# Backward aggregation: one column of two supertiles in each round of twelve is fetched row by row from the SP and Activation queues instead of the Pool gather

A Trainium2 kernel in raw Bass, reviewed for correctness before it was run.

## The reference

~~~python
import numpy as np
import jax
import jax.numpy as jnp
def _softmax(x, axis=-1):
    return jax.nn.softmax(x, axis=axis)
def _gelu(x):
    return jax.nn.gelu(x, approximate=True)
def _silu(x):
    return jax.nn.silu(x)
def _sigmoid(x):
    return jax.nn.sigmoid(x)
def _layernorm(x, axis=-1, eps=1e-05):
    m = jnp.mean(x, axis=axis, keepdims=True)
    v = jnp.var(x, axis=axis, keepdims=True)
    return (x - m) / jnp.sqrt(v + eps)
def _scatter_add(tgt, idx, src, axis=0):
    return tgt.at[idx].add(src)
def _segment_sum(src, seg, n):
    return jax.ops.segment_sum(src, seg, n)
kernel_name = 'mk_gnn_preln_d2_gnn_r16_192b42'
def setup_inputs(seed: int=0):
    np.random.seed(seed)
    _w = jnp.asarray
    def _rec_inputs():
        import jax
        import jax.numpy as jnp
        _gk = jax.random.key(seed)
        x = -0.0006008 + 1.001 * jax.random.normal(jax.random.fold_in(_gk, 1), (3125, 256), jnp.float32)
        src = jax.random.randint(jax.random.fold_in(_gk, 2), (100000,), 0, 3125, jnp.int32)
        dst = jnp.minimum((3125 * jax.random.uniform(jax.random.fold_in(_gk, 3), (100000,)) ** 2.0).astype(jnp.int32), 49999)
        _o = jnp.argsort(dst, stable=True)
        src = src[_o]
        dst = dst[_o]
        edge_attr_64 = 0.000312547 + 1.00004 * jax.random.normal(jax.random.fold_in(_gk, 12), (100000, 64), jnp.float32)
        edge_type_16 = jax.random.randint(jax.random.fold_in(_gk, 14), (100000,), 0, 16, jnp.int32)
        return (x, src, dst, edge_attr_64, edge_type_16)
    x, src, dst, edge_attr_64, edge_type_16 = _rec_inputs()
    def _L0_gnn_setup():
        import jax, jax.numpy as jnp
        import numpy as np
        N, E, H, DE = (625, 15625, 256, 64)
        EPS = 1e-05
        def _lin_init(k, fan_in, shape):
            s = 1.0 / np.sqrt(fan_in)
            return jax.random.uniform(k, shape, jnp.float32, -s, s)
        key = jax.random.key(seed)
        ks = jax.random.split(key, 12)
        x = jax.random.normal(ks[0], (N, H), jnp.float32)
        edge_index = jax.random.randint(ks[1], (2, E), 0, N)
        edge_attr = jax.random.normal(ks[2], (E, DE), jnp.float32)
        d_in = H + DE
        W1 = _lin_init(ks[3], d_in, (d_in, H))
        b1 = _lin_init(ks[4], d_in, (H,))
        W2 = _lin_init(ks[5], H, (H, H))
        b2 = _lin_init(ks[6], H, (H,))
        Wg = _lin_init(ks[7], d_in, (d_in, H))
        bg = _lin_init(ks[8], d_in, (H,))
        gamma = jnp.ones((H,), jnp.float32)
        beta = jnp.zeros((H,), jnp.float32)
        return {'x': x, 'edge_index': edge_index, 'edge_attr': edge_attr, 'W1': W1, 'b1': b1, 'W2': W2, 'b2': b2, 'Wg': Wg, 'bg': bg, 'gamma': gamma, 'beta': beta}
    _L0_gnn_all = _L0_gnn_setup()
    _L0_gnn_in = {k: v for k, v in _L0_gnn_all.items() if k in ('W1', 'b1', 'W2', 'b2', 'Wg', 'bg', 'gamma', 'beta')}
    del _L0_gnn_all
    def _L1_gnn_setup():
        import jax, jax.numpy as jnp
        import numpy as np
        from jax.ops import segment_sum
        N_NODES = 625
        N_EDGES = 10000
        IN_FEAT = 256
        OUT_FEAT = 256
        NUM_RELS = 16
        def _inv_degree(idx, n):
            deg = segment_sum(jnp.ones(idx.shape[0], dtype=jnp.float32), idx, num_segments=n)
            return jnp.where(deg > 0, 1.0 / deg, 0.0)
        def _typed_pass(feat, W, bias, src_idx, dst_idx, etypes, norm_per_edge, n):
            proj = jnp.einsum('ni,rio->rno', feat, W)
            m = proj[etypes, src_idx] + bias
            m = m * norm_per_edge[:, None]
            return segment_sum(m, dst_idx, num_segments=n)
        key = jax.random.key(seed)
        ks = jax.random.split(key, 8)
        feat = jax.random.normal(ks[0], (N_NODES, IN_FEAT), dtype=jnp.float32)
        Wf = jax.random.normal(ks[1], (NUM_RELS, IN_FEAT, OUT_FEAT), dtype=jnp.float32)
        Wb = jax.random.normal(ks[2], (NUM_RELS, IN_FEAT, OUT_FEAT), dtype=jnp.float32)
        loop_weight = jax.random.normal(ks[3], (IN_FEAT, OUT_FEAT), dtype=jnp.float32)
        forward_bias = jnp.zeros((OUT_FEAT,), dtype=jnp.float32)
        backward_bias = jnp.zeros((OUT_FEAT,), dtype=jnp.float32)
        self_bias = jnp.zeros((OUT_FEAT,), dtype=jnp.float32)
        src = jax.random.randint(ks[4], (N_EDGES,), 0, N_NODES, dtype=jnp.int32)
        dst = jax.random.randint(ks[5], (N_EDGES,), 0, N_NODES, dtype=jnp.int32)
        etypes = jax.random.randint(ks[6], (N_EDGES,), 0, NUM_RELS, dtype=jnp.int32)
        return {'feat': feat, 'Wf': Wf, 'Wb': Wb, 'loop_weight': loop_weight, 'forward_bias': forward_bias, 'backward_bias': backward_bias, 'self_bias': self_bias, 'src': src, 'dst': dst, 'etypes': etypes, 'use_dis_weight': 0, 'drop_out': 0}
    _L1_gnn_all = _L1_gnn_setup()
    _L1_gnn_in = {k: v for k, v in _L1_gnn_all.items() if k in ('Wf', 'Wb', 'loop_weight', 'forward_bias', 'backward_bias', 'self_bias')}
    del _L1_gnn_all
    return {'x': x, 'src': src, 'dst': dst, 'edge_attr_64': edge_attr_64, 'edge_type_16': edge_type_16, 'L0_gnn_W1': _L0_gnn_in['W1'], 'L0_gnn_b1': _L0_gnn_in['b1'], 'L0_gnn_W2': _L0_gnn_in['W2'], 'L0_gnn_b2': _L0_gnn_in['b2'], 'L0_gnn_Wg': _L0_gnn_in['Wg'], 'L0_gnn_bg': _L0_gnn_in['bg'], 'L0_gnn_gamma': _L0_gnn_in['gamma'], 'L0_gnn_beta': _L0_gnn_in['beta'], 'L1_gnn_Wf': _L1_gnn_in['Wf'], 'L1_gnn_Wb': _L1_gnn_in['Wb'], 'L1_gnn_loop_weight': _L1_gnn_in['loop_weight'], 'L1_gnn_forward_bias': _L1_gnn_in['forward_bias'], 'L1_gnn_backward_bias': _L1_gnn_in['backward_bias'], 'L1_gnn_self_bias': _L1_gnn_in['self_bias']}
def reference(x, src, dst, edge_attr_64, edge_type_16, L0_gnn_W1, L0_gnn_b1, L0_gnn_W2, L0_gnn_b2, L0_gnn_Wg, L0_gnn_bg, L0_gnn_gamma, L0_gnn_beta, L1_gnn_Wf, L1_gnn_Wb, L1_gnn_loop_weight, L1_gnn_forward_bias, L1_gnn_backward_bias, L1_gnn_self_bias):
    import jax
    import jax.numpy as jnp
    def _L0_gnn_ref(x, edge_index, edge_attr, W1, b1, W2, b2, Wg, bg, gamma, beta):
        import jax, jax.numpy as jnp
        import numpy as np
        N, E, H, DE = (625, 15625, 256, 64)
        EPS = 1e-05
        def _lin_init(k, fan_in, shape):
            s = 1.0 / np.sqrt(fan_in)
            return jax.random.uniform(k, shape, jnp.float32, -s, s)
        src, dst = (edge_index[0], edge_index[1])
        ei = jnp.concatenate([x[src], edge_attr], axis=-1)
        core = jnp.maximum(ei @ W1 + b1, 0.0) @ W2 + b2
        gate = jax.nn.sigmoid(ei @ Wg + bg)
        msg = gate * core
        agg = jax.ops.segment_sum(msg, dst, num_segments=x.shape[0])
        out = agg + x
        mu = jnp.mean(out, axis=-1, keepdims=True)
        var = jnp.var(out, axis=-1, keepdims=True)
        out = (out - mu) * jax.lax.rsqrt(var + EPS) * gamma + beta
        return out
    def _L1_gnn_ref(feat, Wf, Wb, loop_weight, forward_bias, backward_bias, self_bias, src, dst, etypes, use_dis_weight, drop_out):
        import jax, jax.numpy as jnp
        import numpy as np
        from jax.ops import segment_sum
        N_NODES = 625
        N_EDGES = 10000
        IN_FEAT = 256
        OUT_FEAT = 256
        NUM_RELS = 16
        def _inv_degree(idx, n):
            deg = segment_sum(jnp.ones(idx.shape[0], dtype=jnp.float32), idx, num_segments=n)
            return jnp.where(deg > 0, 1.0 / deg, 0.0)
        def _typed_pass(feat, W, bias, src_idx, dst_idx, etypes, norm_per_edge, n):
            proj = jnp.einsum('ni,rio->rno', feat, W)
            m = proj[etypes, src_idx] + bias
            m = m * norm_per_edge[:, None]
            return segment_sum(m, dst_idx, num_segments=n)
        n = feat.shape[0]
        norm_f = _inv_degree(dst, n)[dst]
        m_forward = _typed_pass(feat, Wf, forward_bias, src, dst, etypes, norm_f, n)
        norm_b = _inv_degree(src, n)[src]
        m_backward = _typed_pass(feat, Wb, backward_bias, dst, src, etypes, norm_b, n)
        s = feat @ loop_weight
        s = s + s + self_bias
        return s + m_forward + m_backward
    edge_index = jnp.stack([src, dst])
    h = jnp.maximum(_layernorm(x, axis=-1), 0.0)
    x = x + _L0_gnn_ref(h, edge_index, edge_attr_64, L0_gnn_W1, L0_gnn_b1, L0_gnn_W2, L0_gnn_b2, L0_gnn_Wg, L0_gnn_bg, L0_gnn_gamma, L0_gnn_beta)
    h = jnp.maximum(_layernorm(x, axis=-1), 0.0)
    x = x + _L1_gnn_ref(h, L1_gnn_Wf, L1_gnn_Wb, L1_gnn_loop_weight, L1_gnn_forward_bias, L1_gnn_backward_bias, L1_gnn_self_bias, src, dst, edge_type_16, 0, 0)
    return x
_drawn_inputs = setup_inputs
def setup_inputs(seed=0):
    import zlib
    import numpy as np
    out = dict(_drawn_inputs(seed))
    spreads = {'L0_gnn_gamma': (1.0, 0.2),
     'L0_gnn_beta': (0.0, 0.1),
     'L1_gnn_forward_bias': (0.0, 0.8),
     'L1_gnn_backward_bias': (0.0, 0.8),
     'L1_gnn_self_bias': (0.0, 0.8)}
    factors = {'L0_gnn_bg': 6.03}
    for name, (base, spread) in spreads.items():
        noise = np.random.default_rng([zlib.crc32(name.encode()), seed]).standard_normal(out[name].shape)
        drawn = base * np.exp(spread * noise) if base else spread * noise
        out[name] = jnp.asarray(drawn.astype(out[name].dtype))
    for name, factor in factors.items():
        out[name] = (out[name] * factor).astype(out[name].dtype)
    return out
~~~

## The kernel before

This version passed the check below.

Parts that the change does not touch are left out, as marked.

~~~python
import concourse.bass as bass
from concourse import mybir
from contextlib import ExitStack
F32 = mybir.dt.float32
F32R = mybir.dt.float32r
I32 = mybir.dt.int32
ALU = mybir.AluOpType
ACT = mybir.ActivationFunctionType
AX = mybir.AxisListType
RMAX = bass.bass_isa.ReduceOp.max
P = 128
NODES, H, DE, RELS = 3125, 256, 64, 16
EDGES = 100000
NB = -(-NODES // P)
NPAD = NB * P
LAST = NODES - (NB - 1) * P
J = 4
SE = J * P
ST = -(-EDGES // SE)
COLS = ST * J
HK = H // P
AW = H + 2
NQ = RELS
EPS = 1e-5
NW = 12
XA = 10
GB = 5
TS = 4
OB = 6
SI = COLS // 8
S1 = 12
T1 = 2 * SI + NQ // 2 + 1
S2 = SI // 4 + 1
T2 = T1 + 2 * SI + 4
RG = 4
RI = P // RG
RR = COLS // RG
RP = ST // RG
GS = 4
QS = 24
RS = 12
HS = 6
RF = 8
AHEAD = 3
assert ST == GS + QS * NQ // 2 and QS % GS == 0 and QS == NB - 1
assert ST % 2 == 0 and NQ % 2 == 0 and NB % 5 == 0 and (NB - 1) % OB == 0
assert ST % GS == 0 and COLS % RG == 0 and ST % RG == 0 and SI == S1 * (NQ // 2) + 2 == 2 * (S2 + QS)
assert (ST - GS) % RS == 0 and (ST - GS) % (2 * RF) == 0 and 2 * QS % RF == 0
def gnn_program(nc, x, dst_l, src_l, typ_l, ea_t, W1, b1, W2, b2, Wg, bg, gamma, beta,
                Wrel, Wl, fbias, bbias, sbias, out):
    ptab = nc.dram_tensor("ptab", (NPAD, 2 * H), F32, kind="Internal").ap()
    proj = [nc.dram_tensor(f"proj{d}", (RELS * NPAD, H), F32, kind="Internal").ap() for d in range(2)]
    sorted1 = nc.dram_tensor("sorted1", (P, COLS), F32, kind="Internal").ap()
    sorted2 = nc.dram_tensor("sorted2", (P, COLS), F32, kind="Internal").ap()
    ctx = ExitStack()
    with ctx:
        def sb(name, shape, dt=F32):
            return ctx.enter_context(nc.sbuf_tensor(name, shape, dt))
        def pb(name, shape):
            return ctx.enter_context(nc.psum_tensor(name, shape, F32))
        def sem(name):
            return ctx.enter_context(nc.semaphore(name))
        res = sb("res", [P, NB, H])
        acc = sb("acc", [P, NB, AW])
        stats = sb("stats", [P, NB, 6])
        mv = sb("mv", [P, NB, 2])
        rstd = sb("rstd", [P, NB])
# ... lines 68 to 114 left out
        wraw = fa[:, 8192:10240].rearrange("p (a k r f) -> p a k r f", a=2, k=HK, r=2)
        wred = fa[:, 6800:6800 + 2 * ST].rearrange("p (a s) -> p a s", a=2)
        ohf = onehot[:, :, :, :].rearrange("p a j n -> p a (j n)")
        wex = [t.rearrange("p (a s) -> p a s", a=2) for t in (ohf[0:1, 1, 0:2 * ST], fa[0:1, 7624:7624 + 2 * ST])]
        wall = [t.rearrange("p (a s) -> p a s", a=2) for t in (ohf[:, 2, 0:2 * ST], fa[:, 7232:7232 + 2 * ST])]
        hr = sb("hr", [P, 16896], F32R)
        uT = hr[:, 0:4096].rearrange("p (a c h k e) -> p a c h k e", a=2, c=2, h=2, k=HK)
        eas = hr[:, 4096:5120].rearrange("p (a c e) -> p a c e", a=2, c=2)
        HALVES = (slice(0, DE), slice(DE, 2 * DE))
        msg_all = hr[:, 5120:5120 + 4 * J * AW].rearrange("p (a c j f) -> p a c j f", a=2, c=2, j=J)
        msg_counts = hr[:, 5120:5120 + 4 * J * AW].bitcast(F32).rearrange("p (a c j f) -> p a c j f", a=2, c=2, j=J)[:, :, 0, :, H:AW]
        msg = msg_all[:, :, :, :, 0:H]
        onehot0 = hr[:, 9248:9248 + 3 * SE].rearrange("p (a j n) -> p a j n", a=3, j=J)
        hT = hr[:, 0:12800].rearrange("p (c k n) -> p c k n", c=2, k=HK)
        wsp = hr[:, 12800:16896].rearrange("p (a c k f) -> p a c k f", a=2, c=2, k=HK)
        wtops = hr[:, 12800:14848].rearrange("p (c k f) -> p c k f", c=2, k=HK)
        hTt = hr[:, 14848:15872].rearrange("p (a c k n) -> p a c k n", a=2, c=2, k=HK)
        slot_iota, slot_base = srt[:, 0:P].bitcast(I32), srt[:, P:P + NB].bitcast(I32)
        raw2 = hr[:, 0:RS * J * AW].bitcast(F32).rearrange("p (a j f) -> p a j f", a=RS, j=J)
        onehot2 = [fa[:, c:c + 2 * SE].rearrange("p (j n) -> p j n", j=J) for c in (8192, 9216, 4224, 5248, 2064, 3096)]
        further_onehot = fa[:, 6272:6272 + SE].rearrange("p (j n) -> p j n", j=J)
        PARTS = ((1, 0), (0, 1), (0, 0))
        pu = pb("pu", [P, HK, SE])
        pg = pb("pg", [P, J, H])
        pc = pb("pc", [P, J, H])
        pa = pb("pa", [P, 2, SE])
        pslots = [pu[:, 0, :], pu[:, 1, :], pg[:, 0:2, :].rearrange("p j f -> p (j f)"),
                  pg[:, 2:4, :].rearrange("p j f -> p (j f)"), pc[:, 0:2, :].rearrange("p j f -> p (j f)")]
        pair_sums = [pu[:, :, :], pg[:, :, :].rearrange("p (a j) f -> p a (j f)", a=2), pa[:, :, :]]
        further_sums = pc[:, 0:2, :].rearrange("p j f -> p (j f)")
        iota_p, fbias_p = pc[:, 2, :], pc[:, 3, :]
        s_memset = sem("s_memset")
        s_x = [sem(f"s_xin{k}") for k in range(2)]
        s_wt = sem("s_wt")
# ... lines 149 to 185 left out
        s_plan = sem("s_plan")
        s_gath = [[sem(f"s_gath{k}_{h}") for h in range((2, RF, RS)[k])] for k in range(3)]
        s_back = sem("s_back")
        s_ea = [sem(f"s_ea{k}") for k in range(2)]
# ... lines 190 to 192 left out
        s_gsum = sem("s_gsum")
        s_gate = sem("s_gate")
        s_core = sem("s_core")
        s_msg = sem("s_msg")
        s_mhi = sem("s_mhi")
        s_mlo = sem("s_mlo")
        s_oh = [sem(f"s_oh{k}") for k in range(3)]
        s_agg = [sem(f"s_agg{k}") for k in range(3)]
        s_add = [sem(f"s_add{k}") for k in range(3)]
        s_xoh = [sem(f"s_xoh{k}") for k in range(3)]
        s_xadd = [sem(f"s_xadd{k}") for k in range(3)]
        s_ones = sem("s_ones")
        s_xagg = [sem(f"s_xagg{k}") for k in range(3)]
        s_self = sem("s_self")
        s_sb = sem("s_sb")
        s_selfadd = sem("s_selfadd")
        s_zero = [sem(f"s_zero{k}") for k in range(2)]
        s_wrel = [sem(f"s_wrel{k}") for k in range(2)]
        s_proj = sem("s_proj")
        s_pev = [sem(f"s_pev{k}") for k in range(5)]
        s_pst = [sem(f"s_pst{k}") for k in range(5)]
        s_g1 = [sem(f"s_g1_{k}") for k in range(2)]
        s_mean = sem("s_mean")
        s_scale = sem("s_scale")
        s_scaled = sem("s_scaled")
# ... lines 218 to 221 left out
        def past(s, n):
            return not isinstance(s, int) or s >= n
        def group(g):
            return range(GB * g, GB * (g + 1))
        def turned(k, b):
            bank = (pa[:, 0, 0:H], pa[:, 1, 0:H], pc[:, 2, :])[b % (3 if k else 2)]
            return bank.rearrange("p (k n) -> p k n", k=HK)
        def evacuate(eng, copy, q, b):
            n = b % 5
            eng.wait_ge(s_proj, NB * q + b + 1)
            if b >= 5:
                eng.wait_ge(s_pst[n], 16 * (5 * q + b // 5))
            elif past(q, 1):
                eng.wait_ge(s_pst[n], 16 * 5 * q)
            copy(pstage[n].rearrange("p r f -> p (r f)"), pslots[n]).then_inc(s_pev[n], 1)
        def supertiles(eng):
            yield 0, 0, 0
            yield 1, 1, 0
            with eng.Fori(0, ST // 2 - 1) as i:
                yield 2 * i + 2, 0, i + 1
                yield 2 * i + 3, 1, i + 1
        def windows_of(eng, k, s, n):
            _, words = nc.values_load_multi_w_load_instructions(
                win[k][0:1, bass.ds(s, n)], engines=(eng.engine,), min_val=0, max_val=(1 << 24) - 1,
                skip_runtime_bounds_check_because="the program packs them")
            return [(bounded(eng, w & 31), bounded(eng, (w >> 5) & 31), (w >> 10) & 0x3FFF) for w in words]
        def bounded(eng, v):
            return eng.snap(nc.s_assert_within(v, 0, NB - 1, skip_runtime_bounds_check_because="they are blocks' numbers"))
        def quads(eng):
            for n in range(GS):
                yield n, n, 0
            with eng.Fori(1, ST // GS) as i:
                for n in range(GS):
                    yield GS * i + n, n, i
        @block.sync
        def _(sp):
            for c, (b0, b1_) in enumerate(((0, XA), (XA, NB - 1))):
                sp.dma_start(res[:, b0:b1_, :], x[b0 * P:b1_ * P, :].rearrange("(b p) f -> p b f", p=P)).then_inc(s_x[c], 16)
            sp.wait_ge(s_xzero, 1)
            sp.dma_start(res[0:LAST, NB - 1, :], x[(NB - 1) * P:NODES, :]).then_inc(s_xlast, 16)
            for t, a in ((gamma_b, gamma), (beta_b, beta), (sbias_b, sbias), (fbias_b, fbias)):
# ... lines 263 to 268 left out
            for s, par, pair in supertiles(sp):
                if past(s, 2):
                    sp.wait_ge(s_eal, s - 1)
                sp.dma_start(ea[:, par, :], ea_t[bass.ds(s, 1), :, :].rearrange("o d e -> (o d) e")).then_inc(s_ea[par], 16)
            wv = Wrel.rearrange("(q r) (k p) f -> q p k r f", r=2, p=P)
            pv = [proj[d].rearrange("(q r b p) f -> q p b r f", r=2, b=NB, p=P) for d in range(2)]
            def load_weights(q, par):
                for kk in range(HK):
                    sp.dma_start(wraw[:, par, kk, :, :],
                                 wv[bass.ds(q, 1), :, kk, :, :].rearrange("q p r f -> (q p) r f")).then_inc(s_wrel[par], 16)
            def store_projections(q, d):
                for b in range(NB):
                    n = b % 5
                    sp.wait_ge(s_pev[n], 5 * q + b // 5 + 1)
                    sp.dma_start(pv[d][bass.ds(q - d * (NQ // 2), 1), :, b, :, :].rearrange("q p r f -> (q p) r f"),
                                 pstage[n]).then_inc(s_pst[n], 16)
            def relations(i, d, last=False):
                for u in range(2):
                    q = 2 * i + u
# ... lines 288 to 301 left out
            for g in range(RG):
                sp.dma_start(key[g * RI:(g + 1) * RI, :].rearrange("i (k r) -> i k r", r=RR),
                             sorted1.rearrange("(k i) (g r) -> g i k r", i=RI, r=RR)[g]).then_inc(s_in1, 16)
            with sp.Fori(NQ // 4, NQ // 4 + 2) as i:
                relations(i, 1)
            sp.wait_ge(s_sort, T2)
            sp.dma_start(sorted2, srt[:, :]).then_inc(s_out2, 16)
            sp.wait_ge(s_out2, 16)
            for g in range(RG):
                for q in range(P // RI):
                    sp.dma_start(key[q * RI:(q + 1) * RI, g * J * RP:(g + 1) * J * RP].rearrange("i (s j) -> i s j", j=J),
                                 sorted2.rearrange("(g i) (s q j) -> g q i s j", i=RI, q=P // RI, j=J)[g, q]).then_inc(s_back, 16)
            with sp.Fori(NQ // 4 + 2, NQ // 2 - 1) as i:
                relations(i, 1)
            relations(NQ // 2 - 1, 1, last=True)
            for n in range(5):
                sp.wait_ge(s_pst[n], 16 * 5 * NQ)
            for b in range(0, NB - 1, OB):
                sp.wait_ge(s_final, b + OB)
                sp.dma_start(out[b * P:(b + OB) * P, :].rearrange("(b p) f -> p b f", p=P), res[:, b:b + OB, :]).then_inc(s_out, 16)
            sp.wait_ge(s_final, NB)
            sp.dma_start(out[(NB - 1) * P:NODES, :], res[0:LAST, NB - 1, :]).then_inc(s_out, 16)
            sp.wait_ge(s_out, 16 * ((NB - 1) // OB + 1))
        @block.gpsimd
        def _(pool):
            nc.gpsimd.iota(slot_iota, pattern=[[1, P]], base=0, channel_multiplier=0)
            nc.gpsimd.iota(slot_base, pattern=[[P, NB]], base=0, channel_multiplier=0)
            nc.gpsimd.memset(ident[:, :], 0.0).then_inc(s_pool, 1)
            pool.wait_ge(s_pool, 1)
            nc.gpsimd.affine_select(out=ident[:, :], in_=ident[:, :], compare_op=ALU.not_equal, fill=1.0,
                                    base=0, pattern=[[-1, P]], channel_multiplier=1).then_inc(s_memset, 1)
            def reduce_windows(k):
                pool.wait_ge(s_wmm[k], 1)
                nc.gpsimd.partition_all_reduce(wall[k].rearrange("p a s -> p (a s)"),
                                               wred.rearrange("p a s -> p (a s)"), P, RMAX).then_inc(s_wall[k], 1)
            for k in range(3):
                for c, more in ((s_xoh[k], 0), (s_xagg[k], 0), (s_xadd[k], 1)):
                    pool.sem_inc(c, NB + more)
            reduce_windows(0)
            for k in range(TS):
                pool.wait_ge(s_tabst[k], 16 * -(-(NB - k) // TS))
            pool.wait_ge(s_idx, 48)
            nc.gpsimd.tensor_copy(slot[:, 0:2, :].rearrange("p a j -> p (a j)"), src_t[:, 0:2 * J]).then_inc(s_plan, 1)
            pool.wait_ge(s_ready, 1)
            def gather_nodes(s, n):
                if past(s, 2):
                    pool.wait_ge(s_u, s - 1)
                    pool.wait_ge(s_gsum, s - 1)
                pool.wait_ge(s_plan, s if past(s, 2) else 1)
                pool.sem_inc(s_go, 1)
                for j in range(J):
                    if j == J // 2 and past(s, 3):
                        pool.wait_ge(s_msg, s - 2)
                        pool.sem_inc(s_go, 1)
                    pool.indirect_dma_start(pbuf[:, n % 2, j, :], None, ptab[:, :],
                                            bass.IndirectOffsetOnAxis(ap=slot[:, n, j:j + 1], axis=0)
                                            ).then_inc(s_gath[0][n % 2], 16)
                    if not isinstance(s, int) or s + 2 < ST:
                        of = s + 2 if isinstance(s, int) else pool.snap(nc.s_assert_within(s + 2, 0, ST - 1, skip_runtime_bounds_check_because="the last are left out"))
                        last = nc.gpsimd.tensor_copy(slot[:, (n + 2) % GS, j:j + 1], src_t[:, bass.ds(J * of + j, 1)])
                        if j == J - 1:
                            last.then_inc(s_plan, 1)
            for n in range(GS):
                gather_nodes(n, n)
            with pool.Fori(1, ST // GS - 1) as i:
                for n in range(GS):
                    gather_nodes(GS * i + n, n)
            for n in range(GS):
                gather_nodes(ST - GS + n, n)
            pool.wait_ge(s_zero[0], 1)
            def gather_rows(buffer, table, rows, s, landed):
                for j in range(J):
                    pool.indirect_dma_start(buffer[:, j, 0:H], None, table,
                                            bass.IndirectOffsetOnAxis(ap=rows[:, J * s + j:J * s + j + 1], axis=0)
                                            ).then_inc(landed, 16)
            for n in range(5):
                pool.wait_ge(s_pst[n], 16 * 5 * (NQ // 2))
            pool.wait_ge(s_sb, 1)
            for s in range(ST):
                if s >= RF:
                    pool.wait_ge(s_agg[1], s - RF + 2)
                if s == RF - 1:
                    pool.wait_ge(s_self, NB)
                gather_rows(gbuf[s % RF], proj[0][:, :], row_src, s, s_gath[1][s % RF])
            reduce_windows(1)
            for n in range(5):
                pool.wait_ge(s_pst[n], 16 * 5 * NQ)
            for s in range(ST):
                if s >= RS:
                    pool.wait_ge(s_agg[2], s - RS + 2)
                gather_rows(raw2[:, s % RS, :, :], proj[1][:, :], row_dst, s, s_gath[2][s % RS])
        @block.scalar
        def _(act):
            def sqrt_var(k, g, b0, b1_):
                act.wait_ge(s_var[k], g + 1)
                nc.scalar.activation(rstd[:, b0:b1_], mv[:, b0:b1_, 1], ACT.Sqrt, bias=eps_t[:, 0:1]).then_inc(s_std[k], 1)
            def normalise(k, b, src, func):
                if k == 0 and b in (0, XA):
                    act.wait_ge(s_norm[k], 1 + b // XA)
                elif k == 2 and b % GB == 0:
                    act.wait_ge(s_norm[k], b // GB + 1)
                nc.scalar.activation(acc[:, b, 0:H], src[:, b, 0:H], func, bias=nmr[:, b:b + 1],
                                     scale=rstd[:, b:b + 1]).then_inc(s_h[k], 1)
            for n, w in enumerate((W1, Wg)):
                act.dma_start(wtop[:, :, n * H:(n + 1) * H], w[0:H, :].rearrange("(k p) f -> p k f", p=P)).then_inc(s_wt, 16)
            for n, b in enumerate((b1, bg)):
                act.dma_start(brow[:, n * H:(n + 1) * H], b.to_broadcast([P, H])).then_inc(s_wt, 16)
            for t, a in ((dst_i, dst_l), (src_t, src_l), (typ_i, typ_l)):
                act.dma_start(t[:, :], a).then_inc(s_idx, 16)
            for n, w in enumerate((W1, Wg)):
                for h in range(2):
                    act.dma_start(wbraw[h * DE:(h + 1) * DE, n * H:(n + 1) * H], w[H:H + DE, :]).then_inc(s_w, 16)
# ... lines 414 to 469 left out
            def transposed_high(b):
                act.wait_ge(s_tr[1], b + 1)
                nc.scalar.copy(hT[:, 0, :, b * P:(b + 1) * P], turned(1, b)).then_inc(s_hhi, 1)
            def relations(i, next_i):
                for u in range(2):
                    if next_i is True or u == 0:
# ... lines 476 to 503 left out
            for b in range(NB):
                evacuate(act, nc.scalar.copy, 1, b)
            with act.Fori(1, NQ // 4) as i:
                relations(i, True)
            with act.Fori(NQ // 4, NQ // 2 - 1) as i:
                relations(i, True)
            relations(NQ // 2 - 1, False)
            act.wait_ge(s_scale, 1)
            for b in range(NB + 2):
                if b < NB:
                    if b >= 4:
                        act.wait_ge(s_mean, b - 3)
                    nc.scalar.activation(pslots[b % 4][:, 0:H], acc[:, b, 0:H], ACT.Copy, scale=inv[:, b:b + 1]).then_inc(s_scaled, 1)
                if b >= 2:
                    act.wait_ge(s_scaled, b - 1)
                    nc.scalar.copy(acc[:, b - 2, :], iota[:, 0:1].to_broadcast([P, AW])).then_inc(s_zero[1], 1)
        @block.tensor
        def _(pe):
            def transposes(k, b):
                pe.wait_ge(s_h[2 * k], b + 1)
                buffers = 3 if k else 2
                if b >= buffers:
                    pe.wait_ge(s_hT[k], b - buffers + 1)
                for kk in range(HK):
                    last = nc.tensor.transpose(turned(k, b)[:, kk, :], acc[:, b, kk * P:(kk + 1) * P], ident[:, :])
                last.then_inc(s_tr[k], 1)
            def table(b):
                pe.wait_ge(s_hT[0], b + 1)
                if b >= 2:
                    pe.wait_ge(s_tabc, b - 1)
                for n, (a, c) in enumerate(PARTS):
                    for kk in range(HK):
                        last = nc.tensor.matmul(pu[:, b % 2, :], hTt[:, b % 2, a, kk, :], wtops[:, c, kk, :],
                                                start=(n == kk == 0), stop=(n == 2 and kk == HK - 1))
                last.then_inc(s_tab, 1)
            def own(b):
                if b >= 2:
                    pe.wait_ge(s_selfadd, b - 1)
# ... lines 542 to 561 left out
            def edge_products(s, par, pair):
# ... lines 563 to 578 left out
                if past(s, 2):
                    core_bias(s - 1)
                pe.wait_ge(s_gath[0][par], 16 * J * (pair + 1))
                for kk in range(HK):
                    for j in range(J):
# ... lines 584 to 587 left out
            def core(s, par):
# ... lines 589 to 595 left out
                last.then_inc(s_core, 1)
            def products(k, bank, at, parts):
                keys = onehot if k else onehot0
                todo = [(j, rows) for rows in parts for j in range(J)]
# ... lines 600 to 603 left out
                return last
            def sum_edges(k, s, par, rows, arrived, w):
                lo, hi, wx = w
                pe.wait_ge(s_oh[k], s + 1)
# ... lines 608 to 610 left out
                pe.wait_ge(s_xadd[k], wx + lo + 1)
                products(k, par, par, rows).then_inc(s_agg[k], 1)
            def sum_further(k, par, rows, w):
                lo, hi, wx = w
                with pe.If(hi > lo):
                    with pe.Fori(lo + 1, hi + 1) as b:
                        pe.wait_ge(s_xadd[k], wx + b)
                        pe.wait_ge(s_xoh[k], wx + b)
                        products(k, 1 - par, 2, rows).then_inc(s_xagg[k], 1)
            def counted(par):
                return [msg_all[:, par, 0, :, :], msg[:, par, 1, :, :]]
            def sum_messages(s, par, w):
                sum_edges(0, s, par, counted(par), (s_mlo, s + 1), w)
            def sum_messages_further(par, w):
                sum_further(0, par, counted(par), w)
            def sum_projections(k, s, n, rnd, w):
                sum_edges(k, s, n % 2, [gbuf[n]], (s_gath[k][n], 16 * J * (rnd + 1)), w)
                sum_further(k, n % 2, [gbuf[n]], w)
            def sum_backward(s, n, rnd, w):
                lo, hi, wx = w
                def products2(out, keys):
                    for j in range(J):
                        last = nc.tensor.matmul(out[:, 0:AW], keys[:, j, :], raw2[:, n, j, :], start=(j == 0), stop=(j == J - 1))
                    return last
                pe.wait_ge(s_oh[2], s + 1)
                pe.wait_ge(s_gath[2][n], 16 * J * (rnd + 1))
                if past(s, 3):
                    pe.wait_ge(s_add[2], s - 2)
                for c in range(2):
                    last = products2(pair_sums[n % 3][:, c, :], onehot2[n % HS][:, :, c * P:(c + 1) * P])
                last.then_inc(s_agg[2], 1)
                with pe.If(hi > lo + 1):
                    with pe.Fori(lo + 2, hi + 1) as b:
                        pe.wait_ge(s_xadd[2], wx + b)
                        pe.wait_ge(s_xoh[2], wx + b)
                        products2(further_sums, further_onehot).then_inc(s_xagg[2], 1)
            edge_products(0, 0, 0)
            edge_products(1, 1, 0)
            pe.wait_ge(s_split, 1)
            core_bias(0)
            core(0, 0)
            pe.wait_ge(s_win[0], 1)
            def l0_pair(i, first=False):
                w = ([None] if first else []) + windows_of(pe, 0, 2 * i - 3 + first, 3 - first)
                for u in range(2):
                    edge_products(2 * i + u, u, i)
# ... lines 657 to 704 left out
            for n, w in enumerate(windows_of(pe, 0, 0, GS)):
                sum_projections(1, n, n, 0, w)
            with pe.Fori(0, NQ // 4) as i:
                for u in range(2):
                    q = 2 * i + NQ // 2 + u
# ... lines 710 to 712 left out
                    for m in range(QS):
                        if m + AHEAD < NB:
                            project(q, u, m + AHEAD, 1)
                        t = QS * u + m
                        if m % GS == 0:
                            w = windows_of(pe, 0, 2 * QS * i + GS + t, GS)
                        sum_projections(1, 2 * QS * i + GS + t, (GS + t) % RF, 2 * QS // RF * i + (GS + t) // RF, w[m % GS])
            pe.wait_ge(s_win[1], 1)
            w4 = windows_of(pe, 1, 0, GS)
            pe.wait_ge(s_ones, 1)
            for n, w in enumerate(w4):
                sum_backward(n, n, 0, w)
            with pe.Fori(0, (ST - GS) // RS) as i:
                for m, w in enumerate(windows_of(pe, 1, RS * i + GS, RS)):
                    sum_backward(RS * i + GS + m, (GS + m) % RS, i + (GS + m) // RS, w)
        @block.vector
        def _(dve):
            n_link = [0]
            def link(ins):
                n_link[0] += 1
                ins.then_inc(s_dve, 1)
                dve.wait_ge(s_dve, n_link[0])
            def ln_statistics(k, src, b0, b1_):
                for b in range(b0, b1_):
                    last = nc.vector.bn_stats(stats[:, b, :], src[:, b, 0:H])
                link(last)
                for b in range(b0, b1_):
# ... lines 740 to 761 left out
            def window_extremes(k, blk):
                v = blk.rearrange("p (s j) -> p s j", j=J)
                nc.vector.tensor_reduce(wred[:, 0, :], v, AX.X, ALU.max)
                link(nc.vector.tensor_reduce(wred[:, 1, :], v, AX.X, ALU.min))
                nc.vector.tensor_scalar(wred[:, 1, :], wred[:, 1, :], -1.0, None, ALU.mult).then_inc(s_wmm[k], 1)
            def windows(k):
                dve.wait_ge(s_wall[k], 1)
# ... lines 769 to 778 left out
                nc.vector.scalar_tensor_tensor(out=win[k][:, :], in0=count, scalar=32.0, in1=first_neg,
                                               op0=ALU.mult, op1=ALU.subtract).then_inc(s_win[k], 1)
            nc.vector.memset(res[:, NB - 1, :], 0.0).then_inc(s_xzero, 1)
            nc.vector.memset(bias_k[:, :, :].bitcast(F32), 0.0)
# ... lines 783 to 785 left out
            def split(parts, raw):
                link(nc.vector.tensor_copy(parts[0], raw))
                nc.vector.tensor_tensor(parts[1], raw, parts[0], ALU.subtract)
            def split_row(parts, raw, row=0):
                link(nc.vector.tensor_copy(parts, raw))
                link(nc.vector.tensor_tensor(raw, raw, parts, ALU.subtract))
# ... lines 792 to 849 left out
            def add_gathered(s, par, pair):
                dve.wait_ge(s_g, s + 1)
                dve.wait_ge(s_gath[0][par], 16 * J * (pair + 1))
                if past(s, 2):
                    dve.wait_ge(s_mlo, s - 1)
# ... lines 855 to 858 left out
            def relu_low(s, par):
                dve.wait_ge(s_relu, s + 1)
                nc.vector.scalar_tensor_tensor(out=uT[:, par, 1, :, :, :].rearrange("p h k e -> p h (k e)"), in0=pu[:, :, :], scalar=0.0,
                                               in1=uT[:, par, 0, :, :, :].rearrange("p h k e -> p h (k e)"),
                                               op0=ALU.max, op1=ALU.subtract).then_inc(s_ulo, 1)
            def one_hot(k, s, par, keys, w):
                lo, hi, wx = w
                if past(s, 2):
                    dve.wait_ge(s_agg[k], s - 1)
                compare(k, par, lo, s, keys).then_inc(s_oh[k], 1)
            def compare(k, at, b, s, keys):
                return match_nodes((onehot0, onehot)[k][:, at, :, :], iota_p[:, 0:P] if k else iota[:, :], b, s, keys)
            def match_nodes(out, numbers, b, s, keys):
                _, _, width = out.shape
                return nc.vector.scalar_tensor_tensor(out=out, in0=numbers.unsqueeze(1).to_broadcast([P, J, width]), scalar=base[:, bass.ds(b, 1)],
# ... lines 874 to 879 left out
            def messages_low(s, par):
# ... lines 881 to 883 left out
                nc.vector.tensor_tensor(msg[:, par, 1, :, :], gate[:, par, :, :], msg[:, par, 0, :, :],
                                        ALU.subtract).then_inc(s_mlo, 1)
            def add_sums(k, s, par, keys, width, w):
                lo, hi, wx = w
                def add_block(b):
# ... lines 889 to 893 left out
                with dve.If(hi > lo):
                    compare(k, 2, bounded(dve, lo + 1), s, keys).then_inc(s_xoh[k], 1)
                dve.wait_ge(s_xadd[k], wx + lo + 1)
                if past(s, 1):
                    dve.wait_ge(s_add[k], s)
                dve.wait_ge(s_agg[k], s + 1)
                t = acc[:, bass.ds(lo, 1), 0:width].rearrange("p o f -> p (o f)")
                nc.vector.tensor_tensor(t, t, pa[:, par, 0:width], ALU.add).then_inc(s_add[k], 1)
                with dve.If(hi > lo):
                    with dve.If(hi > lo + 1):
                        with dve.Fori(lo + 2, hi + 1) as b:
                            add_block(b - 1)
                            compare(k, 2, b, s, keys).then_inc(s_xoh[k], 1)
                    add_block(hi)
            def compare2(s, n, w):
                lo, hi, wx = w
                if past(s, HS):
                    dve.wait_ge(s_agg[2], s - HS + 1)
                match_nodes(onehot2[n], iota_p, lo, s, src_f).then_inc(s_oh[2], 1)
            def add2(s, n, w):
# ... lines 914 to 916 left out
                if past(s, 1):
                    dve.wait_ge(s_add[2], s)
                dve.wait_ge(s_agg[2], s + 1)
                t = acc[:, bass.ds(first, 2), :]
                nc.vector.tensor_tensor(t, t, pair_sums[n % 3][:, :, 0:AW], ALU.add).then_inc(s_add[2], 1)
                with dve.If(hi > lo + 1):
                    with dve.Fori(lo + 2, hi + 1) as b:
# ... lines 924 to 927 left out
                        t = acc[:, bass.ds(b, 1), :].rearrange("p o f -> p (o f)")
                        nc.vector.tensor_tensor(t, t, further_sums[:, 0:AW], ALU.add).then_inc(s_xadd[2], 1)
            def add_first(s, par, w):
                lo, hi, wx = w
                dve.wait_ge(s_xadd[0], wx + lo + 1)
                if past(s, 1):
                    dve.wait_ge(s_add[0], s)
                dve.wait_ge(s_agg[0], s + 1)
                t = acc[:, bass.ds(lo, 1), 0:AW].rearrange("p o f -> p (o f)")
                nc.vector.tensor_tensor(t, t, pa[:, par, 0:AW], ALU.add).then_inc(s_add[0], 1)
                with dve.If(hi > lo):
                    compare(0, 2, bounded(dve, lo + 1), s, dst_f).then_inc(s_xoh[0], 1)
            def add_further(s, par, w):
                lo, hi, wx = w
                def add_block(b):
# ... lines 943 to 945 left out
                    t = acc[:, bass.ds(b, 1), 0:AW].rearrange("p o f -> p (o f)")
                    nc.vector.tensor_tensor(t, t, pa[:, 1 - par, 0:AW], ALU.add).then_inc(s_xadd[0], 1)
                with dve.If(hi > lo):
                    with dve.If(hi > lo + 1):
# ... lines 950 to 964 left out
            edge_keys()
            dve.wait_ge(s_win[0], 1)
            add_gathered(0, 0, 0)
            relu_low(0, 0)
# ... lines 969 to 1065 left out
            def keep_sorted(before, it, n):
                if not isinstance(it, int):
                    it = dve.snap(nc.s_assert_within(it, 0, SI - n, skip_runtime_bounds_check_because="the callers see to it"))
                dve.wait_ge(s_sort, before)
                nc.vector.tensor_copy(srt[:, bass.ds(8 * it, 8 * n)], tops[:, 0:8 * n]).then_inc(s_sort, 1)
            def sort_relation(q):
                before = (2 * S1 + 1) * q
# ... lines 1073 to 1149 left out
            windows(1)
            dve.wait_ge(s_win[1], 1)
            for n in range(5):
                dve.wait_ge(s_pst[n], 16 * 5 * NQ)
            for n, w2 in enumerate(windows_of(dve, 1, 0, 2)):
                compare2(n, n, w2)
            add_sums(1, ST - 1, 1, dst_f, H, w)
            dve.wait_ge(s_xadd[1], w[2] + w[1] + 1)
            dve.wait_ge(s_add[1], ST)
            nc.vector.memset(ones_c[:, :], 1.0).then_inc(s_scale, 1)
            for b in range(NB + 2):
                if b < NB:
                    forward_bias(b).then_inc(s_fterm, 1)
                if b >= 2:
                    dve.wait_ge(s_fterm, b - 1)
                    dve.wait_ge(s_scaled, b - 1)
                    nc.vector.tensor_tensor(res[:, b - 2, :], pslots[(b - 2) % 4][:, 0:H], res[:, b - 2, :], ALU.add).then_inc(s_mean, 1)
            dve.wait_ge(s_mean, NB)
            nc.vector.memset(raw2[:, :, :, H:AW], 1.0).then_inc(s_ones, 1)
            dve.wait_ge(s_zero[1], NB)
            def backward(s0, n0, w, ahead):
                for m in range(len(w)):
                    if m + 4 < len(w):
                        compare2(s0 + m + 4, (n0 + m + 4) % HS, w[m + 4])
                    if m < len(w) - ahead:
                        add2(s0 + m, (n0 + m) % HS, w[m])
            for n, w2 in enumerate(windows_of(dve, 1, 2, 2)):
                compare2(n + 2, n + 2, w2)
            backward(0, 0, windows_of(dve, 1, 0, 2 * GS), GS)
            with dve.Fori(0, (ST - GS) // HS - 1) as i:
                backward(HS * i + GS, GS, windows_of(dve, 1, HS * i + GS, HS + GS), GS)
            w = windows_of(dve, 1, ST - HS, HS)
# ... lines 1182 to 1186 left out
_INS = ['x', 'dst_l', 'src_l', 'typ_l', 'ea_t', 'W1', 'b1', 'W2', 'b2', 'Wg', 'bg', 'gamma', 'beta',
        'Wrel', 'Wl', 'fbias', 'bbias', 'sbias']
def kernel(**inputs):
# ... lines 1190 to 1212 left out
    for name in _INS:
        a = np.ascontiguousarray(named[name])
        arrays["in_" + name] = a
        args.append(nc.dram_tensor("in_" + name, a.shape, mybir.dt.from_np(a.dtype), kind="ExternalInput").ap())
    args.append(nc.dram_tensor("out_0", (NODES, H), F32, kind="ExternalOutput").ap())
# ... lines 1218 to 1221 left out
~~~

## The change

The backward phase is paced by the Pool queue's indirect gathers, four for each supertile. The change takes the fourth column of two of every twelve supertiles away from Pool. Its row numbers go through DRAM into two one-partition lists, and SP and Activation each read them into registers and issue 64 plain row DMAs into a side buffer. TensorE uses that buffer as the fourth operand of those supertiles. The first round is still gathered by Pool, so the lists have time to arrive.

~~~diff
--- before.py
+++ after.py
@@ -41,8 +41,10 @@
 RS = 12
 HS = 6
 RF = 8
 AHEAD = 3
+SIDE = (2, 8)
+SL = 8
 assert ST == GS + QS * NQ // 2 and QS % GS == 0 and QS == NB - 1
 assert ST % 2 == 0 and NQ % 2 == 0 and NB % 5 == 0 and (NB - 1) % OB == 0
 assert ST % GS == 0 and COLS % RG == 0 and ST % RG == 0 and SI == S1 * (NQ // 2) + 2 == 2 * (S2 + QS)
 assert (ST - GS) % RS == 0 and (ST - GS) % (2 * RF) == 0 and 2 * QS % RF == 0
@@ -51,8 +53,9 @@
     ptab = nc.dram_tensor("ptab", (NPAD, 2 * H), F32, kind="Internal").ap()
     proj = [nc.dram_tensor(f"proj{d}", (RELS * NPAD, H), F32, kind="Internal").ap() for d in range(2)]
     sorted1 = nc.dram_tensor("sorted1", (P, COLS), F32, kind="Internal").ap()
     sorted2 = nc.dram_tensor("sorted2", (P, COLS), F32, kind="Internal").ap()
+    side_rows = nc.dram_tensor("side_rows", (2, 2 * (ST - GS) // RS, P // 2), I32, kind="Internal").ap()
     ctx = ExitStack()
     with ctx:
         def sb(name, shape, dt=F32):
             return ctx.enter_context(nc.sbuf_tensor(name, shape, dt))
@@ -132,8 +135,10 @@
         slot_iota, slot_base = srt[:, 0:P].bitcast(I32), srt[:, P:P + NB].bitcast(I32)
         raw2 = hr[:, 0:RS * J * AW].bitcast(F32).rearrange("p (a j f) -> p a j f", a=RS, j=J)
         onehot2 = [fa[:, c:c + 2 * SE].rearrange("p (j n) -> p j n", j=J) for c in (8192, 9216, 4224, 5248, 2064, 3096)]
         further_onehot = fa[:, 6272:6272 + SE].rearrange("p (j n) -> p j n", j=J)
+        side = [fa[:, 6784 + n * AW:6784 + (n + 1) * AW] for n in range(2)]
+        side_list = [fa[32 * e:32 * e + 1, 0:(ST - GS) // RS * P].bitcast(I32) for e in range(2)]
         PARTS = ((1, 0), (0, 1), (0, 0))
         pu = pb("pu", [P, HK, SE])
         pg = pb("pg", [P, J, H])
         pc = pb("pc", [P, J, H])
@@ -201,8 +206,11 @@
         s_add = [sem(f"s_add{k}") for k in range(3)]
         s_xoh = [sem(f"s_xoh{k}") for k in range(3)]
         s_xadd = [sem(f"s_xadd{k}") for k in range(3)]
         s_ones = sem("s_ones")
+        s_side = [[sem(f"s_side{c}_{e}") for e in range(2)] for c in range(2)]
+        s_list = sem("s_list")
+        s_listed = [sem(f"s_listed{e}") for e in range(2)]
         s_xagg = [sem(f"s_xagg{k}") for k in range(3)]
         s_self = sem("s_self")
         s_sb = sem("s_sb")
         s_selfadd = sem("s_selfadd")
@@ -246,8 +254,24 @@
                 skip_runtime_bounds_check_because="the program packs them")
             return [(bounded(eng, w & 31), bounded(eng, (w >> 5) & 31), (w >> 10) & 0x3FFF) for w in words]
         def bounded(eng, v):
             return eng.snap(nc.s_assert_within(v, 0, NB - 1, skip_runtime_bounds_check_because="they are blocks' numbers"))
+        def side_column(i, c):
+            return J * (RS * i + GS + SIDE[c]) + J - 1
+        def fill_sides(eng, e):
+            eng.wait_ge(s_listed[e], 16)
+            for c in range(2):
+                eng.sem_inc(s_side[c][e], 1)
+            with eng.Fori(1, (ST - GS) // RS) as i:
+                for c in range(2):
+                    eng.wait_ge(s_agg[2], RS * i - RS + GS + SIDE[c] + 2)
+                    for t in range(P // 2 // SL):
+                        _, rows = nc.values_load_multi_w_load_instructions(
+                            side_list[e][:, bass.ds(P * i + P // 2 * c + SL * t, SL)], engines=(eng.engine,), min_val=0,
+                            max_val=RELS * NPAD - 1, skip_runtime_bounds_check_because="the program makes them from relations and nodes")
+                        for r, row in enumerate(rows):
+                            at = P // 2 * e + SL * t + r
+                            eng.dma_start(side[c][at:at + 1, 0:H], proj[1][bass.ds(row, 1), :]).then_inc(s_side[c][e], 16)
         def quads(eng):
             for n in range(GS):
                 yield n, n, 0
             with eng.Fori(1, ST // GS) as i:
@@ -315,8 +339,18 @@
                 relations(i, 1)
             relations(NQ // 2 - 1, 1, last=True)
             for n in range(5):
                 sp.wait_ge(s_pst[n], 16 * 5 * NQ)
+            sp.wait_ge(s_wmm[1], 1)
+            for e in range(2):
+                sp.dma_start(side_rows[e].rearrange("k r -> r k"),
+                             row_dst[P // 2 * e:P // 2 * (e + 1), bass.ds(side_column(0, 0), 2 * (ST - GS) // RS, J * RS // 2)],
+                             allow_slow_non_contiguous=True).then_inc(s_list, 16)
+            sp.wait_ge(s_list, 32)
+            sp.wait_ge(s_agg[1], ST)
+            for e in range(2):
+                sp.dma_start(side_list[e], side_rows[e:e + 1, :, :].rearrange("o k r -> o (k r)")).then_inc(s_listed[e], 16)
+            fill_sides(sp, 0)
             for b in range(0, NB - 1, OB):
                 sp.wait_ge(s_final, b + OB)
                 sp.dma_start(out[b * P:(b + OB) * P, :].rearrange("(b p) f -> p b f", p=P), res[:, b:b + OB, :]).then_inc(s_out, 16)
             sp.wait_ge(s_final, NB)
@@ -368,13 +402,15 @@
                     gather_nodes(GS * i + n, n)
             for n in range(GS):
                 gather_nodes(ST - GS + n, n)
             pool.wait_ge(s_zero[0], 1)
-            def gather_rows(buffer, table, rows, s, landed):
-                for j in range(J):
-                    pool.indirect_dma_start(buffer[:, j, 0:H], None, table,
-                                            bass.IndirectOffsetOnAxis(ap=rows[:, J * s + j:J * s + j + 1], axis=0)
-                                            ).then_inc(landed, 16)
+            def gather_row(buffer, table, rows, s, j, landed):
+                pool.indirect_dma_start(buffer[:, 0:H], None, table,
+                                        bass.IndirectOffsetOnAxis(ap=rows[:, J * s + j:J * s + j + 1], axis=0)
+                                        ).then_inc(landed, 16)
+            def gather_rows(buffer, table, rows, s, landed, columns=range(J)):
+                for j in columns:
+                    gather_row(buffer[:, j, :], table, rows, s, j, landed)
             for n in range(5):
                 pool.wait_ge(s_pst[n], 16 * 5 * (NQ // 2))
             pool.wait_ge(s_sb, 1)
             for s in range(ST):
@@ -388,9 +424,17 @@
                 pool.wait_ge(s_pst[n], 16 * 5 * NQ)
             for s in range(ST):
                 if s >= RS:
                     pool.wait_ge(s_agg[2], s - RS + 2)
-                gather_rows(raw2[:, s % RS, :, :], proj[1][:, :], row_dst, s, s_gath[2][s % RS])
+                i, m = (s - GS) // RS, (s - GS) % RS
+                if s >= GS and m in SIDE:
+                    if i == 0:
+                        pool.wait_ge(s_win[1], 1)
+                    gather_rows(raw2[:, s % RS, :, :], proj[1][:, :], row_dst, s, s_gath[2][s % RS], range(J - 1))
+                    if i == 0:
+                        gather_row(side[SIDE.index(m)], proj[1][:, :], row_dst, s, J - 1, s_gath[2][s % RS])
+                else:
+                    gather_rows(raw2[:, s % RS, :, :], proj[1][:, :], row_dst, s, s_gath[2][s % RS])
         @block.scalar
         def _(act):
             def sqrt_var(k, g, b0, b1_):
                 act.wait_ge(s_var[k], g + 1)
@@ -516,8 +560,9 @@
                     nc.scalar.activation(pslots[b % 4][:, 0:H], acc[:, b, 0:H], ACT.Copy, scale=inv[:, b:b + 1]).then_inc(s_scaled, 1)
                 if b >= 2:
                     act.wait_ge(s_scaled, b - 1)
                     nc.scalar.copy(acc[:, b - 2, :], iota[:, 0:1].to_broadcast([P, AW])).then_inc(s_zero[1], 1)
+            fill_sides(act, 1)
         @block.tensor
         def _(pe):
             def transposes(k, b):
                 pe.wait_ge(s_h[2 * k], b + 1)
@@ -625,16 +670,22 @@
                 sum_further(0, par, counted(par), w)
             def sum_projections(k, s, n, rnd, w):
                 sum_edges(k, s, n % 2, [gbuf[n]], (s_gath[k][n], 16 * J * (rnd + 1)), w)
                 sum_further(k, n % 2, [gbuf[n]], w)
-            def sum_backward(s, n, rnd, w):
+            def sum_backward(s, n, rnd, w, own=None, i=None):
                 lo, hi, wx = w
                 def products2(out, keys):
                     for j in range(J):
-                        last = nc.tensor.matmul(out[:, 0:AW], keys[:, j, :], raw2[:, n, j, :], start=(j == 0), stop=(j == J - 1))
+                        rows = raw2[:, n, j, :] if own is None or j < J - 1 else side[own]
+                        last = nc.tensor.matmul(out[:, 0:AW], keys[:, j, :], rows, start=(j == 0), stop=(j == J - 1))
                     return last
                 pe.wait_ge(s_oh[2], s + 1)
-                pe.wait_ge(s_gath[2][n], 16 * J * (rnd + 1))
+                if own is None:
+                    pe.wait_ge(s_gath[2][n], 16 * J * (rnd + 1))
+                else:
+                    pe.wait_ge(s_gath[2][n], 16 * (J - 1) * i + 16 * J * (1 + (GS + SIDE[own]) // RS))
+                    for e in range(2):
+                        pe.wait_ge(s_side[own][e], 16 * P // 2 * i + 1)
                 if past(s, 3):
                     pe.wait_ge(s_add[2], s - 2)
                 for c in range(2):
                     last = products2(pair_sums[n % 3][:, c, :], onehot2[n % HS][:, :, c * P:(c + 1) * P])
@@ -723,9 +774,9 @@
             for n, w in enumerate(w4):
                 sum_backward(n, n, 0, w)
             with pe.Fori(0, (ST - GS) // RS) as i:
                 for m, w in enumerate(windows_of(pe, 1, RS * i + GS, RS)):
-                    sum_backward(RS * i + GS + m, (GS + m) % RS, i + (GS + m) // RS, w)
+                    sum_backward(RS * i + GS + m, (GS + m) % RS, i + (GS + m) // RS, w, SIDE.index(m) if m in SIDE else None, i)
         @block.vector
         def _(dve):
             n_link = [0]
             def link(ins):
@@ -1164,8 +1215,10 @@
                     dve.wait_ge(s_fterm, b - 1)
                     dve.wait_ge(s_scaled, b - 1)
                     nc.vector.tensor_tensor(res[:, b - 2, :], pslots[(b - 2) % 4][:, 0:H], res[:, b - 2, :], ALU.add).then_inc(s_mean, 1)
             dve.wait_ge(s_mean, NB)
+            for t in side:
+                nc.vector.memset(t[:, H:AW], 1.0)
             nc.vector.memset(raw2[:, :, :, H:AW], 1.0).then_inc(s_ones, 1)
             dve.wait_ge(s_zero[1], NB)
             def backward(s0, n0, w, ahead):
                 for m in range(len(w)):
~~~

## The check

The check is the build for the chip, then a run in the instruction-level simulator with its race detector on. The run must end, and the outputs must be finite and agree with the reference within bounds. The ways it can end:

A. it passes
B. a data race: two accesses to the same memory (SBUF, PSUM or DRAM) that nothing orders, a PSUM bank conflict among them
C. a semaphore race: a wait that different increments can meet, or an increment or clear that is not ordered with a wait and can change what the wait sees
D. deadlock or hang: instructions wait on each other for ever, whether the build finds the cycle, the simulator stops, or the run times out
E. NaN or inf turns up in an output or on the way
F. wrong values: finite, but they differ from the reference by more than the check allows
G. a read of memory that was never written or still holds another tile's data, or an access out of bounds
H. the build refuses the kernel: no space, an operand or instruction that the hardware rules do not allow, or a check of the builder such as low-precision accumulation
I. the chip stops the program with an error

## The review, before the run

**Index layout.** `side_column(0, 0)` is 4·6+3 = 27 and the step is 24. Column 27+24k is therefore (i, c) with k = 2i+c, and the last is 771 < 784. `side_rows[e]` is stored as k·64+r. The load at `P * i + P // 2 * c + SL * t` reads the same k·64+r, and the destination is `P // 2 * e + SL * t + r`. That matches what the gather gave partition p. The last load of the list ends at 1920+64+56+8 = 2048, the list's length.

**`s_gath[2]` counts.**
- m=2 uses slot 6. Its first use (s=6) brings 3+1 gathers, 64, and each later one 48. The wait is 48i+64.
- m=8 uses slot 0. It has 64 from s=0, 64 from s=12, then 48 a round. The wait is 48i+128, because `(GS + SIDE[own]) // RS` is 1.
- The other slots keep four gathers and the old wait.
- s=0 has (s-GS)%RS = 8, but `s >= GS` excludes it.

**`s_side` counts.** Each of the four semaphores gets 1, then 64·16 = 1024 a round. TensorE waits for `16 * P // 2 * i + 1`, which is every increment so far. Round i+1 cannot add early: the filler waits for `s_agg[2]` at the previous user's index plus 2. The maximum is 15361.

**Reuse of `side`.** `s_agg[2] >= s_prev + 2` means the next supertile's edge products are done, so the further-block products of `s_prev` are too. The first refill waits for 8, which needs s=7, and its user is s=18. For c=1 it waits for 14 and serves s=24. There is no cycle.

**Overlap in `fa`.**
- `side` covers 6784–7300. `further_onehot` ends at 6784, so they only touch.
- `wred` (6800–7192) and `wall[1]` (from 7232) lie under it. Pool waits for `s_win[1]` before the first side gather, and VectorE's memsets come after its own `s_win[1]` wait.
- The memset fills columns H:AW and the DMAs fill 0:H. `s_ones`, on the later raw2 memset of the same in-order engine, covers both.

**`side_list`.** It lies in columns 0–2048 of partitions 0 and 32. The views at 2064 and above clear it. The old content is probably `gbuf[0]` and `gbuf[1]`, last used by s=192 and s=193. SP waits for `s_agg[1] >= ST`, which is past both, further products included. If `gbuf[3]` (s=195) lay there, the further products of s=195 could still read it, and this would be a race. The definition of `gbuf` is not shown. Buffers of 1024 columns in order from column 0 would make it unlikely.

**Other ordering.** `row_dst` is read after `s_wmm[1]`, the same order Pool's gathers already relied on. Both DRAM list writes are awaited with `s_list >= 32`. SP waits for all projection stores before it sends the lists. Activation inherits that order through `s_listed[1]`. The Trainium skill's DMA page says only the full completion count orders a dependent DMA; these waits take it.

**Deadlock.** Pool now stops at s=6 for `s_win[1]`. VectorE needs only `s_wall[1]`, which Pool issued earlier. SP and Activation owe nobody anything while they fill. Outputs come after the fill, and `s_final` does not depend on them.

**Build.** The casts are consistent: `fa` and `raw2` are F32, the list is I32, and no HWDGE DMA casts. Starting at partition 32 is a natural engine start. The 4-byte strided store carries `allow_slow_non_contiguous=True`. A crude bound on the stepped slice (27+32·24 = 795 > 784) could refuse it, though the true last element is inside. Eight live row registers is modest beside TensorE's twelve words of windows.

**Uninitialised data.** The fourth column of raw2 slot 6 is never gathered, but only `side` is read in its place. Slot 0's is filled for s=0.

**Numerics.** The same rows are summed in the same order.

The place that deserves least trust is `side_list` over the low columns of `fa`, then the stepped-slice DMA.

A 0.68, B 0.09, C 0.04, D 0.04, E 0.01, F 0.03, G 0.03, H 0.07, I 0.01

Forecast: A

## The result

The version passed the check. It also gave the right result on a Trainium2 chip.

## An earlier try

An earlier version of this change read memory that it had not written, or went out of bounds:

~~~text
RuntimeError: Attempt to read data for sbuf tensor fa (id: 36) accessed memory that's partially uninitialized
~~~

From that version to this one:

~~~diff
--- before.py
+++ after.py
@@ -665,32 +665,32 @@
             def counted(par):
                 return [msg_all[:, par, 0, :, :], msg[:, par, 1, :, :]]
             def sum_messages(s, par, w):
                 sum_edges(0, s, par, counted(par), (s_mlo, s + 1), w)
             def sum_messages_further(par, w):
                 sum_further(0, par, counted(par), w)
             def sum_projections(k, s, n, rnd, w):
                 sum_edges(k, s, n % 2, [gbuf[n]], (s_gath[k][n], 16 * J * (rnd + 1)), w)
                 sum_further(k, n % 2, [gbuf[n]], w)
-            def sum_backward(s, n, rnd, w, c=None, i=None):
+            def sum_backward(s, n, rnd, w, own=None, i=None):
                 lo, hi, wx = w
                 def products2(out, keys):
                     for j in range(J):
-                        rows = raw2[:, n, j, :] if c is None or j < J - 1 else side[c]
+                        rows = raw2[:, n, j, :] if own is None or j < J - 1 else side[own]
                         last = nc.tensor.matmul(out[:, 0:AW], keys[:, j, :], rows, start=(j == 0), stop=(j == J - 1))
                     return last
                 pe.wait_ge(s_oh[2], s + 1)
-                if c is None:
+                if own is None:
                     pe.wait_ge(s_gath[2][n], 16 * J * (rnd + 1))
                 else:
-                    pe.wait_ge(s_gath[2][n], 16 * (J - 1) * i + 16 * J * (1 + (GS + SIDE[c]) // RS))
+                    pe.wait_ge(s_gath[2][n], 16 * (J - 1) * i + 16 * J * (1 + (GS + SIDE[own]) // RS))
                     for e in range(2):
-                        pe.wait_ge(s_side[c][e], 16 * P // 2 * i + 1)
+                        pe.wait_ge(s_side[own][e], 16 * P // 2 * i + 1)
                 if past(s, 3):
                     pe.wait_ge(s_add[2], s - 2)
                 for c in range(2):
                     last = products2(pair_sums[n % 3][:, c, :], onehot2[n % HS][:, :, c * P:(c + 1) * P])
                 last.then_inc(s_agg[2], 1)
                 with pe.If(hi > lo + 1):
                     with pe.Fori(lo + 2, hi + 1) as b:
                         pe.wait_ge(s_xadd[2], wx + b)
                         pe.wait_ge(s_xoh[2], wx + b)
~~~

## Which parts matter

Each of these was run through the same check:

- the change without its part at lines 372 to 392 (from `def gather_rows(buffer, table, rows, s, landed):`) of the kernel before: read memory that it had not written, or went out of bounds ("RuntimeError: Attempt to read data for sbuf tensor fa (id: 36) accessed memory that's partially uninitialized")
- the change without its part at lines 633 to 1168 (from `last = nc.tensor.matmul(out[:, 0:AW], keys[:, j, :], raw2[:, n, j, :],`) of the kernel before: deadlocked ("DeadlockException: Deadlock detected! / simulate(): machine quiescent with 5 timeline(s) still parked — deadlock: /   core 0 I-15530: parked on SemWait { wait: SyncWait { sync_type: semaphore, id: 174, ant_name: Some("s_gath2_6"), wait_mode: sem_ge_reg, wait_value: None, wait_reg: Some("PE_tmp_15427") }, receive_overhead_ns: 12 }")

## Why

**Which buffer the fourth matmul reads.** `rows = raw2[:, n, j, :] if own is None or j < J - 1 else side[own]` sits in the nested `products2`, and Python looks `own` up when `products2` is called. The earlier try named this parameter `c`, and `sum_backward` also runs `for c in range(2):`.

That loop rebinds the variable the closure reads. At each edge-product call `c` was 0 or 1 and never None, so every supertile took its fourth operand from `side[c]`. The first backward supertile, s=0, would already read `side[0]` and then `side[1]`. No wait put Pool's gather for s=6 ahead of the first read, and `side[1]` could hold no rows yet: its first rows come with Pool's gathers for s=12, which wait for `s_agg[2]` at 2. This agrees with the earlier try's "accessed memory that's partially uninitialized" in `fa`. The semaphore waits stand before the loop, so they still saw the caller's value. The rename is the whole difference between the two versions.

**First contents of `side`.** Round 0 comes from Pool: `gather_row(side[SIDE.index(m)], proj[1][:, :], row_dst, s, J - 1, s_gath[2][s % RS])`. With the Pool part left out, all four columns go to `raw2`. The wait of 64 at s=6 is then met and `s_side` is at least 1, but columns 0:H of `side[0]` hold no rows. That run stopped with the same error text about `fa`. Columns H:AW come from `nc.vector.memset(t[:, H:AW], 1.0)`, placed before the memset that carries `s_ones`.

**Counts on `s_gath[2]`.** Slot 6 gets 64 at s=6, then 48 at s=18 and on each later use. The new wait `16 * (J - 1) * i + 16 * J * (1 + (GS + SIDE[own]) // RS)` gives 64 and then 112.

With the TensorE part left out (the same run also left out VectorE's memsets of `side`), the old wait at s=18 (trip i=1) asks for 128 while only 112 come. Pool's three gathers for s=18 stand earlier in its code. Its next increments of that slot belong to s=30, which needs `s_agg[2]` at 20. TensorE has passed s=0 to 17, so that count is 18. Pool can go no further than its wait for s=29, which needs 19. The run shows TensorE parked on `s_gath2_6`; where the other four timelines stood is not printed.

**`side` refilled by SP and Activation.** A refill for trip i first waits for `RS * i - RS + GS + SIDE[c] + 2`, one supertile past the previous user. That user's further-block products stand earlier in TensorE's program. TensorE waits on each queue's semaphore for `16 * P // 2 * i + 1`, the sum of every increment so far, and the next round cannot be issued before TensorE has passed. So early increments of one row DMA cannot stand in for an unfinished one. A bound two lower would let a refill meet its reader (not run).

**Memory shared in `fa`.** The two side buffers lie over `wred` and over the first columns of `wall[1]` (7232 to 7299). Pool waits for `s_win[1]` before the first side gather. The row lists lie at columns 0 to 2047, and SP loads them only after `s_agg[1]` has reached ST. The race detector reported nothing there. The definition of `gbuf` is left out, so its exact overlap with the lists is not settled. No run removed the `s_agg[1]` wait, and the run that left out Pool's `s_win[1]` wait left out the side gathers with it, so neither wait was tested by itself.

## On a chip

On a chip the 64 small DMAs that share one semaphore may arrive in any order. The Trainium skill's DMA page says only a full count means the data has landed, and the code waits for the full sum of all rounds issued. The version also gave the right result on a Trainium2 chip, though how often it was run there is not shown.

## The review in hindsight

The forecast was right. It rested mainly on the count of `s_gath[2]` for slots 6 and 0, the sum on `s_side`, and the `+ 2` in the refill's wait; the run without the TensorE part deadlocked on `s_gath2_6`, one of the two slots whose counts were worked out.

There is one real gap. The review says of slot 6's fourth column that "only `side` is read in its place", and takes for granted that the other supertiles read `raw2`. It never followed which variable the nested `products2` sees when it is called, inside a function that also loops over `c`. In this version `own` is distinct and the claim holds. In the earlier try exactly that spot was the fault, and the review as written would not have caught it.

The place named as least trusted, the lists in the low columns of `fa`, gave no trouble. The builder accepted the stepped slice that was feared under H.

## What to carry to other kernels

When a nested function picks a buffer by an argument of the enclosing function, check that no loop in that enclosing function reuses the name, because the value is looked up at the call. When part of a slot's traffic moves to another queue, recount that slot's semaphore over several rounds, since a first round can match the old wait and a later one fall short. When many DMAs share one semaphore, check that the reader waits for the sum of everything issued, and that the next batch is held until the reader has passed that wait and finished its reads of the buffer.
